# A change to a kernel

A Trainium2 kernel in Tile. Each change is traced through the code before it is run; then its result is given, and at the end why.

## The inputs

From the reference program:

~~~python
kernel_name = 'mk_cond_seq_d4_seqx_r2_1ec00c'
~~~

The reference program's inputs, by name, type and shape:

~~~text
x: float32 [8, 512, 512]
condB_dt: float32 [8]
itok_B_34_63: int32 [8]
fside_Bx16xSxS_0: float32 [8, 16, 512, 512]
itok_B_0_7: int32 [8]
condB_safetyscore: float32 [8]
mask_Bx1xSxS_bk0: bool [8, 1, 512, 512]
L0_cond_A_grid: float32 [2, 512, 512]
L0_cond_B_grid: float32 [3, 512, 512]
L1_cond_W_ada: float32 [512, 1024]
L1_cond_b_ada: float32 [1024]
L1_cond_Wq: float32 [512, 512]
L1_cond_bq: float32 [512]
L1_cond_Wk: float32 [512, 512]
L1_cond_bk: float32 [512]
L1_cond_Wv: float32 [512, 512]
L1_cond_bv: float32 [512]
L1_cond_Wo: float32 [512, 512]
L1_cond_bo: float32 [512]
L1_cond_W1: float32 [512, 2048]
L1_cond_b1: float32 [2048]
L1_cond_W2: float32 [2048, 512]
L1_cond_b2: float32 [512]
L1_cond_g2: float32 [512]
L1_cond_beta2: float32 [512]
L2_cond_Wi: float32 [8, 512, 2048]
L2_cond_bi: float32 [8, 2048]
L2_cond_Wo: float32 [8, 2048, 512]
L2_cond_bo: float32 [8, 512]
L2_cond_gamma: float32 [8, 512]
L2_cond_beta: float32 [8, 512]
L3_cond_U: float32 [512, 32]
L3_cond_V: float32 [512, 32]
L3_cond_safety_bias: float32 [512]
L3_cond_gate_w1: float32 [128, 512]
L3_cond_gate_b1: float32 [128]
L3_cond_gate_w2: float32 [1, 128]
L3_cond_gate_b2: float32 [1]
L3_cond_resp_w: float32 [512, 32]
L3_cond_resp_b: float32 [512]
~~~

## The kernel

This version passes the check below. Parts that the changes do not touch are left out, as marked.

~~~python
import math
from contextlib import ExitStack
import numpy as np
import concourse.bass as bass
import concourse.tile as tile
from concourse import mybir
from concourse.masks import make_identity
from concourse._compat import with_exitstack
F32 = mybir.dt.float32
BF16 = mybir.dt.bfloat16
I32 = mybir.dt.int32
U8 = mybir.dt.uint8
# ... lines 13 to 15 left out
PSUM = bass.MemoryType.PSUM
NB = 8
S = 512
D = 512
P = 128
R = 4
NH = 16
HD = 32
FF = 2048
NJ = FF // P
KC = D // P
RK = 32
NEG = -1.0e30
QSCALE = 1.0 / math.sqrt(HD)
# ... lines 30 to 35 stand in the diff
    const = ctx.enter_context(tc.tile_pool(name="const", bufs=1))
    small = ctx.enter_context(tc.tile_pool(name="small", bufs=4))
    xp = ctx.enter_context(tc.tile_pool(name="xp", bufs=1))
    ident = const.tile([P, P], F32, name="ident")
    make_identity(nc, ident)
    mhalf = const.tile([P, R], F32, name="mhalf")
    nc.gpsimd.memset(mhalf, -0.5)
    phalf = const.tile([P, 1], F32, name="phalf")
    nc.gpsimd.memset(phalf, 0.5)
    sc1 = const.tile([P, KC, NB], F32, name="sc1")
    shift = const.tile([P, KC, NB], F32, name="shift")
    eidx = const.tile([1, NB], I32, name="eidx")
    nc.sync.dma_start(eidx, a["eidx"][None, :])
    sigs = const.tile([P, NB], F32, name="sigs")
    nc.sync.dma_start(sigs, a["safety"][None, :].to_broadcast([P, NB]))
    nc.scalar.activation(sigs, sigs, AF.Sigmoid)
    xt = [xp.tile([P, R, D], F32, name=f"x{b}", tag=f"x{b}") for b in range(NB)]
# ... lines 53 to 58 left out
    def layernorm(dst, src, eps, tag, pin=lambda i: i):
        n = len(src)
        st = small.tile([P, n, 6], F32, name=f"{tag}_st", tag=f"{tag}_st")
        mv = small.tile([P, n, 2], F32, name=f"{tag}_mv", tag=f"{tag}_mv")
        for r in range(n):
            pin(nc.vector.bn_stats(st[:, r, :], src[r]))
            pin(nc.vector.bn_aggr(mv[:, r, :], st[:, r, :]))
        rs = rstd_of(mv[:, :, 1], eps, n, tag, pin)
        for r in range(n):
            pin(
                nc.vector.tensor_scalar(
                    dst[r], src[r], mv[:, r, 0:1], rs[:, r : r + 1], ALU.subtract, ALU.mult
                )
            )
    with tc.tile_pool(name="emb", bufs=1) as ep, tc.tile_pool(name="emb_ps", bufs=1, space=PSUM) as eps_:
# ... lines 74 to 113 left out
        for m in range(KC):
            nc.vector.tensor_scalar(sc1[:, m, :], pe[:, m, :], bada[:, m : m + 1], 1.0, ALU.add, ALU.add)
            nc.vector.tensor_scalar(shift[:, m, :], pe[:, KC + m, :], bada[:, KC + m : KC + m + 1], None, ALU.add)
    grid_stage(tc, a, const, small, xt, layernorm, ident)
    io = ctx.enter_context(tc.tile_pool(name="io", bufs=1))
    g2 = const.tile([P, 2, KC], F32, name="g2")
    nc.scalar.dma_start(g2[:, 0, :], a["g2"])
    nc.scalar.dma_start(g2[:, 1, :], a["beta2"])
# ... lines 122 to 129 stand in the diff
    nc.sync.dma_start(t, a["W1"].rearrange("(k p) f -> p k f", p=P)[:, :, g * D : (g + 1) * D])
def load_w2(nc, t, a, g):
    nc.sync.dma_start(t, a["W2"][g * D : (g + 1) * D, :].rearrange("(j p) d -> p j d", p=P))
def grid_stage(tc, a, const, small, xt, layernorm, ident):
    nc = tc.nc
    with ExitStack() as ctx:
        cp = ctx.enter_context(tc.tile_pool(name="coef", bufs=1))
        ihalf = cp.tile([P, P], F32, name="ihalf")
        nc.gpsimd.tensor_scalar_mul(ihalf, ident, 0.5)
# ... lines 139 to 145 left out
        b2 = cp.tile([P, R + 2, D], F32, name="b2")
# ... lines 147 to 185 left out
        with tc.tile_pool(name="raw", bufs=1) as rp:
# ... lines 187 to 189 left out
            b1 = rp.tile([P, R, D], F32, name="b1")
# ... lines 191 to 201 left out
        with tc.tile_pool(name="edge", bufs=1) as gp:
# ... lines 203 to 236 left out
            s1 = gp.tile([n, D], F32, name="s1")
# ... lines 238 to 248 left out
        wp = ctx.enter_context(tc.tile_pool(name="l0", bufs=1))
        ps = ctx.enter_context(tc.tile_pool(name="l0_ps", bufs=2, space=PSUM))
        for b in range(NB):
# ... lines 252 to 255 left out
            def add(w, rows, first=False, last=False):
                for r in range(R):
                    nc.tensor.matmul(acc[r], lhsT=w, rhs=rows(r), start=first, stop=last)
# ... lines 259 to 276 left out
            add(ident, lambda r: ga[:, r, 0:512])
            add(ident, lambda r: gb[:, r, 1:513], last=True)
            x = xt[b]
# ... lines 280 to 282 left out
                )
            nc.scalar.activation(x, x, AF.Relu)
            nc.sync.dma_start(x[0:1, 0, :], xe[b : b + 1, :])
# ... lines 286 to 292 stand in the diff
        pp = ctx.enter_context(tc.tile_pool(name="ap", bufs=2))
        ps = ctx.enter_context(tc.tile_pool(name="a_ps", bufs=1, space=PSUM))
        pin = tc.keep_in_program_order
        def mm(out, lhsT, rhs, start, stop):
            pin(nc.tensor.matmul(out, lhsT=lhsT, rhs=rhs, start=start, stop=stop))
        def tp(out, src):
            pin(nc.tensor.transpose(out, src, ident))
# ... lines 300 to 308 left out
        bo = wp.tile([P, D], F32, name="bo")
# ... lines 310 to 323 left out
        def x1_in(b, c):
            tr = ps.tile([P, R, P], F32, name=f"xtr_{b}_{c}", tag="tr", bufs=2)
            for r in range(R):
                tp(tr[:, r, :], xt[b][:, r, c * P : (c + 1) * P])
            t = io.tile([P, S], F32, name=f"x1_{b}_{c}", tag="x1", bufs=4)
# ... lines 329 to 336 left out
            tr = ps.tile([P, KC, P], F32, name=f"xb_{b}_{r}", tag="tr", bufs=2)
# ... lines 338 to 364 left out
        def k_block(b, c):
            pr = ps.tile([P, S], F32, name=f"pk_{b}_{c}", tag="m")
            half = block(
# ... lines 368 to 374 left out
        def v_block(b, m):
            pr = ps.tile([P, D], F32, name=f"pv_{b}_{m}", tag="m")
            half = block(
# ... lines 378 to 383 left out
            t = io.tile([P, D], F32, name=f"v_{b}_{m}", tag=f"v{m}", bufs=2)
            pin(nc.scalar.copy(t, pr))
            vs[b, m] = t
        def o_block(b, r, tag="m"):
            o = ps.tile([P, D], F32, name=f"o_{b}_{r}", tag=tag)
            half = block(
                o, lambda k: cts[b, k][:, r * P : (r + 1) * P], lambda k: w["Wo"][:, k, :]
            )
# ... lines 392 to 402 stand in the diff
            for r in range(R):
                pin(nc.vector.bn_stats(st[:, r, :], xt[0][:, r, :]))
                pin(nc.vector.bn_aggr(mv[:, r, :], st[:, r, :]))
            v = small.tile([P, R], F32, name="h0_v", tag="h0_v", bufs=1)
            pin(nc.vector.tensor_scalar(v, mv[:, :, 1], LN_EPS, None, ALU.add))
            rs = small.tile([P, R], F32, name="h0_r", tag="h0_r", bufs=1)
            pin(nc.gpsimd.tensor_tensor(rs, v, mhalf, ALU.pow))
# ... lines 410 to 416 stand in the diff
                    ALU.subtract, ALU.mult,
# ... lines 418 to 424 stand in the diff
            pin(
                nc.vector.tensor_scalar(
                    hT0[c], tr.rearrange("f r p -> f (r p)"), g2[:, 0, c : c + 1],
                    g2[:, 1, c : c + 1], ALU.mult, ALU.add,
# ... lines 429 to 462 left out
        bias, ss, sums = {}, {}, {}
# ... lines 464 to 516 left out
                tr = ps.tile([P, KC, P], F32, name=f"tr_{b}_{c}_{r}_{h}", tag="tr", bufs=2)
# ... lines 518 to 525 left out
                ctxs[b, c] = ps.tile([P, R, P], F32, name=f"ctx_{b}_{c}", tag="ctx")
# ... lines 527 to 539 left out
            rw = pp.tile([P, 4, HD], F32, name=f"rw_{b}_{c}_{r}", tag="rw", bufs=4)
# ... lines 541 to 543 left out
            rb = ps.tile([P, R, P], F32, name=f"rb_{b}_{c}", tag="tr", bufs=2)
# ... lines 545 to 574 left out
        for i in range(n + 2):
            now = units[i] if i < n else None
# ... lines 577 to 582 left out
            for u in range(2):
                if old:
                    turned(*old, u)
                if now:
                    softmax(*now, u)
                next(jobs, None)
            drain(jobs)
            if pair and two[2] == R - 1:
                divide(two[0], two[1])
            if old:
# ... lines 593 to 662 stand in the diff
        def inverse_norm(n2):
            d = small.tile([n, 1], F32, name="gs_d", tag="gs_d")
            pin(nc.gpsimd.tensor_tensor(d, n2, phalf[:n], ALU.pow))
            pin(nc.vector.tensor_scalar(d, d, GS_EPS, None, ALU.add))
            r = small.tile([n, 1], F32, name="gs_r", tag="gs_r")
            pin(nc.vector.reciprocal(r, d))
            return r
        def gs_a(i):
            qb = ap.tile([n, D], F32, name=f"qb_{i}", tag="qb", bufs=1)
            for o in (0, RK):
                pin(
                    nc.gpsimd.dma_start(
                        qb[o : o + RK, :], qm[o + i : o + i + 1, None, :].to_broadcast([1, RK, D])
                    )
                )
            qbs[i] = qb
        def gs_b(i):
            qb = qbs.pop(i)
            n2 = square(qb, qb, "gn")
            dot = square(qm, qb, "gd")
            r = inverse_norm(n2)
            al = small.tile([n, 1], F32, name=f"al_{i}", tag="gs_al")
            pin(nc.vector.tensor_scalar(al, dot, r, r, ALU.mult, ALU.mult))
            pin(nc.vector.tensor_tensor(al, al, below[:, i : i + 1], ALU.mult))
            pin(nc.vector.scalar_tensor_tensor(qm, qb, al, qm, ALU.mult, ALU.add))
            if i + 1 < RK:
# ... lines 689 to 947 stand in the diff
    sel = np.zeros((2 * RK, RK, 2 * RK), np.float32)
    below = np.zeros((2 * RK, RK), np.float32)
    for i in range(RK):
        sel[i, i, :RK] = 1.0
        sel[RK + i, i, RK:] = 1.0
        below[i + 1 : RK, i] = -1.0
        below[RK + i + 1 :, i] = -1.0
# ... lines 955 to 962 left out
def lay_out(i):
    def columns(v):
        return v.reshape(-1, P).T
    x, A, B = i["x"], i["L0_cond_A_grid"], i["L0_cond_B_grid"]
# ... lines 967 to 1022 left out
~~~

## The check

Each version is built for the chip and then run in the instruction-level simulator with its race detector on. The run must end, and the outputs must be finite and agree with the reference within bounds. A version can fail by a data race, a semaphore race, a deadlock, NaN or inf, wrong values, a read of memory that it has not written, or a refusal by the build. The simulator fills memory that was never written with NaN and refuses most reads of bytes that still belong to an earlier tile. Tile gives a tile its slot at its first write; tiles of one tag take their slots in the order in which the code first writes them, while other ready work may be reordered; a deadlock over slots is found when the kernel is built.

## Change 1, to the kernel above

~~~diff
--- before.py
+++ after.py
@@ -30,6 +30,8 @@
 LN_EPS = 1e-5
 LN_EPS2 = 1e-12
 GS_EPS = 1e-8
+HOME_I = (1, 2, 3, 4)
+HOME_O = (5, 6, 0, 7)
 @with_exitstack
 def fused_kernel(ctx: ExitStack, tc: tile.TileContext, a: dict):
     nc = tc.nc
@@ -122,8 +124,10 @@
     b1 = const.tile([P, NJ], F32, name="b1")
     nc.scalar.dma_start(b1, a["b1"])
     wl3 = const.tile([P, KC, RK], F32, name="wl3")
-    first = attention_stage(tc, a, small, xt, ident, sc1, shift, io, g2, mhalf)
-    mlp_stage(tc, a, small, io, xt, ident, eidx, sigs, layernorm, phalf, wl3, g2, b1, first)
+    dram = ctx.enter_context(tc.tile_pool(name="x1_dram", bufs=1, space=bass.MemoryType.DRAM))
+    x1d = [dram.tile([P, R, D], F32, name=f"x1d_{b}") for b in range(NB)]
+    first = attention_stage(tc, a, small, xp, xt, x1d, ident, sc1, shift, io, g2, mhalf)
+    mlp_stage(tc, a, small, xp, io, x1d, ident, eidx, sigs, layernorm, phalf, wl3, g2, b1, first)
 def w8(pool, name):
     return pool.tile([P, KC, D], F32, name=name, tag="w8", bufs=4)
 def load_w1(nc, t, a, g):
@@ -286,7 +290,7 @@
             nc.sync.dma_start(x[P - 1 : P, R - 1, :], xe[NB + b : NB + b + 1, :])
             rows = [x[:, r, :] for r in range(R)]
             layernorm(rows, rows, LN_EPS, "ln0")
-def attention_stage(tc, a, small, xt, ident, sc1, shift, io, g2, mhalf):
+def attention_stage(tc, a, small, xp, xt, x1d, ident, sc1, shift, io, g2, mhalf):
     nc = tc.nc
     with ExitStack() as ctx:
         wp = ctx.enter_context(tc.tile_pool(name="aw", bufs=1))
@@ -392,11 +396,19 @@
             yield half(0)
             yield half(1)
             pin(nc.vector.tensor_tensor(xt[b][:, r, :], o, xt[b][:, r, :], ALU.add))
-        head, h0, hT0 = {}, {}, {}
-        def head_weights():
-            for n in ("w1_0", "w2_0", "w1_1"):
-                head[n] = w8(io, n)
-                (load_w1 if n[1] == "1" else load_w2)(nc, head[n], a, int(n[3]))
+        head, h0, hT0, wi0, wo0 = {}, {}, {}, {}, {}
+        def head_load(t):
+            if t < 8 and t % 2 == 0:
+                g = t // 2
+                wi0[g] = xp.tile([P, KC, D], F32, name=f"w1_{g}", tag=f"x{HOME_I[g]}", bufs=1)
+                load_w1(nc, wi0[g], a, g)
+            elif t in (9, 11, 13, 16):
+                g = (9, 11, 13, 16).index(t)
+                wo0[g] = xp.tile([P, KC, D], F32, name=f"w2_{g}", tag=f"x{HOME_O[g]}", bufs=1)
+                load_w2(nc, wo0[g], a, g)
+            elif t == 15:
+                head["x"] = w8(io, "x_0")
+                nc.sync.dma_start(head["x"], x1d[0])
         def head_stats():
             st = small.tile([P, R, 6], F32, name="h0_st", tag="h0_st", bufs=1)
             mv = small.tile([P, R, 2], F32, name="h0_mv", tag="h0_mv", bufs=1)
@@ -410,7 +422,7 @@
             head["mv"], head["rs"] = mv, rs
         def head_norm(r):
             mv, rs = head["mv"], head["rs"]
-            h0[r] = io.tile([P, D], F32, name=f"h0_{r}", tag="x1", bufs=4)
+            h0[r] = io.tile([P, D], F32, name=f"h0_{r}", tag=f"v{r}", bufs=2)
             pin(
                 nc.vector.tensor_scalar(
                     h0[r], xt[0][:, r, :], mv[:, r, 0:1], rs[:, r : r + 1],
@@ -418,7 +430,7 @@
                 )
             )
         def head_turn(c):
-            hT0[c] = io.tile([P, S], F32, name=f"hT0_{c}", tag=f"v{c}", bufs=2)
+            hT0[c] = io.tile([P, S], F32, name=f"hT0_{c}", tag="x1", bufs=4)
             tr = ps.tile([P, R, P], F32, name=f"h0tr_{c}", tag="tr", bufs=2)
             for r in range(R):
                 tp(tr[:, r, :], h0[r][:, c * P : (c + 1) * P])
@@ -593,70 +605,49 @@
                 inverse(*old)
             if i + 3 < n:
                 load_bias(*units[i + 3])
-            if now == (NB - 1, 0, 2):
-                head_weights()
+            if now and now[0] == NB - 1:
+                head_load(4 * now[1] + now[2])
+            if now and now[0] and now[1:] == (2, 1):
+                nc.sync.dma_start(x1d[now[0] - 1], xt[now[0] - 1])
             if i + 2 < n:
                 add_mask(*units[i + 2])
             if i + 1 < n:
                 scores(*units[i + 1])
         for r in range(R):
             drain(o_block(NB - 1, r, ("m", "s0", "s1", "s2")[r]))
-        head["w2_1"] = w8(io, "w2_1")
-        load_w2(nc, head["w2_1"], a, 1)
-        return head, hT0
-def mlp_units(nc, ps, ap, hT, w1, b1, func, w2, hooks, tag, rows=range(R)):
-    lo, n = rows[0] * P, len(rows) * P
-    y = {r: ps.tile([P, D], F32, name=f"y_{tag}_{r}", tag=f"y{r}", bufs=1) for r in rows}
-    acts = {}
-    def second(j):
-        for r in rows:
-            nc.tensor.matmul(
-                y[r], lhsT=acts[j][:, r * P - lo : (r + 1) * P - lo], rhs=w2(j),
-                start=(j == 0), stop=(j == NJ - 1),
-            )
-    for j in range(NJ):
-        for emit in hooks.get(j, []):
-            emit()
-        u = ps.tile([P, n], F32, name=f"u_{tag}_{j}", tag="u")
-        for k in range(KC):
-            nc.tensor.matmul(
-                u, lhsT=w1(j, k), rhs=hT[k][:, lo : lo + n], start=(k == 0), stop=(k == KC - 1)
-            )
-        acts[j] = ap.tile([P, n], F32, name=f"act_{tag}_{j}", tag="act", bufs=3)
-        nc.scalar.activation(acts[j], u, func, bias=b1[:, j : j + 1])
-        if j:
-            second(j - 1)
-    second(NJ - 1)
-    return y
-def mlp_stage(tc, a, small, io, xt, ident, eidx, sigs, layernorm, phalf, wl3, g2, b1, first):
+        nc.sync.dma_start(x1d[NB - 1], xt[NB - 1])
+        head_load(16)
+        return wi0, wo0, head["x"], hT0
+def mlp_stage(tc, a, small, xp, io, x1d, ident, eidx, sigs, layernorm, phalf, wl3, g2, b1, first):
     nc = tc.nc
+    H = 256
+    NG = 4
+    pin = tc.keep_in_program_order
     with ExitStack() as ctx:
         wp = ctx.enter_context(tc.tile_pool(name="fw", bufs=1))
         ap = ctx.enter_context(tc.tile_pool(name="fa", bufs=2))
         ps = ctx.enter_context(tc.tile_pool(name="f_ps", bufs=2, space=PSUM))
-        def home(g, name):
-            if g < 2:
-                return w8(io, name)
-            return wp.tile([P, KC, D], F32, name=name, tag="w", bufs=4)
-        head, hT0 = first
-        w1, w2 = [head["w1_0"], head["w1_1"]], [head["w2_0"], head["w2_1"]]
-        for g in (2, 3):
-            w1.append(home(g, f"w1_{g}"))
-            load_w1(nc, w1[g], a, g)
-            w2.append(home(g, f"w2_{g}"))
-            load_w2(nc, w2[g], a, g)
-        b2 = wp.tile([P, D], F32, name="b2row")
-        nc.scalar.dma_start(b2, a["b2"][None, :].to_broadcast([P, D]))
+        dp = ctx.enter_context(tc.tile_pool(name="x2_dram", bufs=1, space=bass.MemoryType.DRAM))
+        x2d = [dp.tile([P, R, D], F32, name=f"x2d_{b}") for b in range(NB)]
+        def mm(out, lhsT, rhs, start, stop):
+            pin(nc.tensor.matmul(out, lhsT=lhsT, rhs=rhs, start=start, stop=stop))
+        def tp(out, src, idn=ident):
+            pin(nc.tensor.transpose(out, src, idn))
+        def add(out, x, y, op=ALU.add):
+            pin(nc.vector.tensor_tensor(out, x, y, op))
+        def gadd(out, x, y, op=ALU.add):
+            pin(nc.gpsimd.tensor_tensor(out, x, y, op))
+        def quad(t, i, j):
+            return t[:, 2 * i : 2 * i + 2, H * j : H * j + H]
         n = 2 * RK
         qm = wp.tile([n, D], F32, name="qm")
-        nc.scalar.dma_start(qm[0:RK, :], a["UT"])
-        nc.scalar.dma_start(qm[RK:n, :], a["VT"])
+        nc.gpsimd.dma_start(qm[0:RK, :], a["UT"])
+        nc.gpsimd.dma_start(qm[RK:n, :], a["VT"])
         below = wp.tile([n, RK], F32, name="below")
-        nc.scalar.dma_start(below, a["c_below"])
+        nc.gpsimd.dma_start(below, a["c_below"])
         qbs = {}
-        pin = tc.keep_in_program_order
         def square(src, other, tag):
-            junk = ap.tile([n, D], F32, name=f"junk_{tag}", tag="junk", bufs=1)
+            junk = ap.tile([n, D], F32, name=f"junk_{tag}", tag="tmp", bufs=4)
             s = small.tile([n, 1], F32, name=f"{tag}_s", tag=f"{tag}_s")
             pin(nc.vector.tensor_tensor_reduce(junk, src, other, 1.0, 0.0, ALU.mult, ALU.add, s))
             return s
@@ -689,259 +680,434 @@
                 gs_a(i + 1)
         def low_rank():
             r = inverse_norm(square(qm, qm, "gn"))
-            nc.vector.tensor_scalar(qm, qm, r, None, ALU.mult)
+            pin(nc.vector.tensor_scalar(qm, qm, r, None, ALU.mult))
             tr = ps.tile([P, KC, n], F32, name="qtr", tag="tr")
             for c in range(KC):
-                nc.tensor.transpose(tr[:, c, :], qm[:, c * P : (c + 1) * P], ident[:n, :n])
-            qd = ap.tile([P, KC, n], F32, name="qd", tag="qd", bufs=1)
-            nc.vector.tensor_copy(qd, tr)
+                tp(tr[:, c, :], qm[:, c * P : (c + 1) * P], ident[:n, :n])
+            qd = ap.tile([P, KC, n], F32, name="qd", tag="qb", bufs=1)
+            pin(nc.vector.tensor_copy(qd, tr))
             pg = ps.tile([RK, RK], F32, name="pg", tag="tr")
             for c in range(KC):
-                nc.tensor.matmul(
-                    pg, lhsT=qd[:, c, RK:n], rhs=qd[:, c, RK:n], start=(c == 0), stop=(c == KC - 1)
-                )
-            g = ap.tile([RK, RK], F32, name="gram", tag="gram", bufs=1)
-            nc.vector.tensor_copy(g, pg)
+                mm(pg, qd[:, c, RK:n], qd[:, c, RK:n], c == 0, c == KC - 1)
+            g = small.tile([RK, RK], F32, name="gram", tag="gram", bufs=1)
+            pin(nc.vector.tensor_copy(g, pg))
             ph = ps.tile([RK, RK], F32, name="ph", tag="tr")
-            nc.tensor.matmul(ph, lhsT=g, rhs=qm[0:RK, 0:RK], start=True, stop=True)
-            h = ap.tile([RK, RK], F32, name="hmat", tag="hmat", bufs=1)
-            nc.vector.tensor_copy(h, ph)
+            mm(ph, g, qm[0:RK, 0:RK], True, True)
+            h = small.tile([RK, RK], F32, name="hmat", tag="hmat", bufs=1)
+            pin(nc.vector.tensor_copy(h, ph))
             pw = ps.tile([P, KC, RK], F32, name="pw", tag="tr")
             for c in range(KC):
-                nc.tensor.matmul(
-                    pw[:, c, :], lhsT=qm[0:RK, c * P : (c + 1) * P], rhs=h, start=True, stop=True
-                )
-            nc.vector.tensor_copy(wl3, pw)
-        hs, hTs = {}, {0: hT0}
-        def add_b2(b):
-            pin(
-                nc.gpsimd.tensor_tensor(
-                    xt[b], xt[b], b2[:, None, :].to_broadcast([P, R, D]), ALU.add
-                )
-            )
-        def norm(b):
-            h = [io.tile([P, D], F32, name=f"h_{b}_{r}", tag="x1", bufs=4) for r in range(R)]
-            layernorm(h, [xt[b][:, r, :] for r in range(R)], LN_EPS, "ln1", pin)
-            hs[b] = h
-            add_b2(b)
-        def turn(b):
-            h, hT = hs.pop(b), []
-            for c in range(KC):
-                t = io.tile([P, S], F32, name=f"hT_{b}_{c}", tag=f"v{c}", bufs=2)
-                tr = ps.tile([P, R, P], F32, name=f"htr_{b}_{c}", tag="tr")
-                for r in range(R):
-                    nc.tensor.transpose(tr[:, r, :], h[r][:, c * P : (c + 1) * P], ident)
+                mm(pw[:, c, :], qm[0:RK, c * P : (c + 1) * P], h, True, True)
+            pin(nc.vector.tensor_copy(wl3, pw))
+        b2 = ap.tile([P, D], F32, name="b2row", tag="bo_e", bufs=1)
+        nc.gpsimd.dma_start(b2, a["b2"][None, :].to_broadcast([P, D]))
+        gw1 = wp.tile([P, KC, P], F32, name="gw1")
+        nc.gpsimd.dma_start(gw1, a["gw1T"].rearrange("(k p) m -> p k m", p=P))
+        gb1 = wp.tile([P, 1], F32, name="gb1")
+        nc.gpsimd.dma_start(gb1, a["gb1"])
+        gw2c = wp.tile([P, 1], F32, name="gw2c")
+        nc.gpsimd.dma_start(gw2c, a["gw2T"])
+        gw2 = wp.tile([P, P], F32, name="gw2")
+        gb2 = wp.tile([P, 1], F32, name="gb2")
+        nc.gpsimd.dma_start(gb2, a["gb2"][None, :].to_broadcast([P, 1]))
+        rw = wp.tile([P, D], F32, name="rw")
+        for r in range(R):
+            nc.gpsimd.dma_start(rw[r * RK : (r + 1) * RK, :], a["respT"])
+        rb = wp.tile([P, D], F32, name="rb")
+        nc.gpsimd.dma_start(rb, a["resp_b"][None, :].to_broadcast([P, D]))
+        sb = ap.tile([P, D], F32, name="sb", tag="qb", bufs=1)
+        nc.gpsimd.dma_start(sb, a["safety_bias"][None, :].to_broadcast([P, D]))
+        ones = wp.tile([P, P], F32, name="ones")
+        def constants():
+            pin(nc.vector.tensor_copy(gw2, gw2c.to_broadcast([P, P])))
+            add(rb, rb, sb)
+            pin(nc.gpsimd.memset(ones, 0.0))
+            for r in range(R):
+                pin(nc.gpsimd.memset(ones[r * RK : r * RK + 1, :], 1.0))
+        NQ = 2 * NB
+        wis, wos, xs, bts, tbs, wss, extra = {}, {}, {}, {}, {}, {}, {}
+        wis[0], wos[0], xs[0], bts[0] = first
+        def expert(q):
+            e = nc.sync.value_load(eidx[0:1, q - NB : q - NB + 1], min_val=0, max_val=7)
+            return bass.ds(e, 1)
+        def load_wi(q, g):
+            t = xp.tile([P, KC, D], F32, name=f"wi_{q}_{g}", tag=f"x{HOME_I[g]}", bufs=1)
+            if q < NB:
+                load_w1(nc, t, a, g)
+            else:
+                nc.sync.dma_start(
+                    t,
+                    a["Wi"][expert(q), :, g * D : (g + 1) * D].rearrange(
+                        "o (k p) f -> p (o k) f", p=P
+                    ),
+                )
+            wis.setdefault(q, {})[g] = t
+        def load_wo(q):
+            one = expert(q) if q >= NB else None
+            wos[q] = {}
+            for g in range(NG):
+                t = xp.tile([P, KC, D], F32, name=f"wo_{q}_{g}", tag=f"x{HOME_O[g]}", bufs=1)
+                if q < NB:
+                    load_w2(nc, t, a, g)
+                else:
+                    nc.sync.dma_start(
+                        t,
+                        a["Wo_e"][one, g * D : (g + 1) * D, :].rearrange(
+                            "o (j p) d -> p (o j) d", p=P
+                        ),
+                    )
+                wos[q][g] = t
+        def load_extra(q):
+            one = expert(q)
+            bi = ap.tile([P, NJ], F32, name=f"bi_{q}", tag="bi")
+            nc.sync.dma_start(bi, a["bi"][one].rearrange("o p j -> p (o j)"))
+            rows = []
+            for n_, bufs in (("bo_e", 1), ("gamma", 2), ("beta", 2)):
+                t = ap.tile([P, D], F32, name=f"{n_}_{q}", tag=n_, bufs=bufs)
+                nc.sync.dma_start(t, a[n_][one, :].to_broadcast([P, D]))
+                rows.append(t)
+            cols = ap.tile([P, 2, KC], F32, name=f"cols_{q}", tag="cols")
+            for i, n_ in enumerate(("gamma", "beta")):
+                nc.sync.dma_start(
+                    cols[:, i, :], a[n_][one, :].rearrange("o (k p) -> p (o k)", p=P)
+                )
+            extra[q] = bi, rows, cols
+        def load_x(q):
+            xs[q] = w8(io, f"x_{q}")
+            nc.sync.dma_start(xs[q], x1d[q] if q < NB else x2d[q - NB])
+        def add_row(q):
+            row = b2 if q < NB else extra[q][1][0]
+            gadd(xs[q], xs[q], row[:, None, :].to_broadcast([P, R, D]))
+        hs = {}
+        def norm(q):
+            h = [ap.tile([P, D], F32, name=f"h_{q}_{r}", tag="tmp", bufs=4) for r in range(R)]
+            layernorm(h, [xs[q][:, r, :] for r in range(R)], LN_EPS, "ln1", pin)
+            hs[q] = h
+        def turn(q, c):
+            t = io.tile([P, S], F32, name=f"bt_{q}_{c}", tag="x1", bufs=4)
+            tr = ps.tile([P, R, P], F32, name=f"btr_{q}_{c}", tag="tr")
+            for r in range(R):
+                src = hs[q][r] if q < NB else xs[q][:, r, :]
+                tp(tr[:, r, :], src[:, c * P : (c + 1) * P])
+            trv = tr.rearrange("f r p -> f (r p)")
+            if q < NB:
                 pin(
                     nc.vector.tensor_scalar(
-                        t, tr.rearrange("f r p -> f (r p)"), g2[:, 0, c : c + 1],
-                        g2[:, 1, c : c + 1], ALU.mult, ALU.add,
+                        t, trv, g2[:, 0, c : c + 1], g2[:, 1, c : c + 1], ALU.mult, ALU.add
                     )
                 )
-                hT.append(t)
-            hTs[b] = hT
-        gw1 = wp.tile([P, KC, P], F32, name="gw1")
-        nc.scalar.dma_start(gw1, a["gw1T"].rearrange("(k p) m -> p k m", p=P))
-        gb1 = wp.tile([P, 1], F32, name="gb1")
-        nc.scalar.dma_start(gb1, a["gb1"])
-        gw2c = wp.tile([P, 1], F32, name="gw2c")
-        nc.scalar.dma_start(gw2c, a["gw2T"])
-        gw2 = wp.tile([P, P], F32, name="gw2")
-        nc.vector.tensor_copy(gw2, gw2c.to_broadcast([P, P]))
-        gb2 = wp.tile([P, 1], F32, name="gb2")
-        nc.scalar.dma_start(gb2, a["gb2"][None, :].to_broadcast([P, 1]))
-        rw = wp.tile([P, D], F32, name="rw")
-        for r in range(R):
-            nc.scalar.dma_start(rw[r * RK : (r + 1) * RK, :], a["respT"])
-        rb = wp.tile([P, D], F32, name="rb")
-        nc.scalar.dma_start(rb, a["resp_b"][None, :].to_broadcast([P, D]))
-        sb = ap.tile([P, D], F32, name="sb", tag="bo_e")
-        nc.scalar.dma_start(sb, a["safety_bias"][None, :].to_broadcast([P, D]))
-        nc.vector.tensor_tensor(rb, rb, sb, ALU.add)
-        ones = wp.tile([P, P], F32, name="ones")
-        nc.gpsimd.memset(ones, 0.0)
-        for r in range(R):
-            nc.gpsimd.memset(ones[r * RK : r * RK + 1, :], 1.0)
-        weights = {}
-        def load(b):
-            e = nc.sync.value_load(eidx[0:1, b : b + 1], min_val=0, max_val=7)
-            one = bass.ds(e, 1)
-            bi = ap.tile([P, NJ], F32, name=f"bi_{b}", tag="bi")
-            nc.sync.dma_start(bi, a["bi"][one].rearrange("o p j -> p (o j)"))
-            rows = []
-            for n in ("bo_e", "gamma", "beta"):
-                t = ap.tile([P, D], F32, name=f"{n}_{b}", tag=n)
-                nc.sync.dma_start(t, a[n][one, :].to_broadcast([P, D]))
-                rows.append(t)
-            cols = ap.tile([P, 2, KC], F32, name=f"cols_{b}", tag="cols")
-            for i, n in enumerate(("gamma", "beta")):
-                nc.sync.dma_start(cols[:, i, :], a[n][one, :].rearrange("o (k p) -> p (o k)", p=P))
-            wi, wo = [], []
-            for g in range(4):
-                wi.append(home(g, f"wi_{b}_{g}"))
-                nc.sync.dma_start(
-                    wi[g],
-                    a["Wi"][one, :, g * D : (g + 1) * D].rearrange("o (k p) f -> p (o k) f", p=P),
-                )
-                wo.append(home(g, f"wo_{b}_{g}"))
-                nc.sync.dma_start(
-                    wo[g],
-                    a["Wo_e"][one, g * D : (g + 1) * D, :].rearrange("o (j p) d -> p (o j) d", p=P),
-                )
-            weights[b] = bi, wi, wo, rows, cols
-        xT = {}
-        def expert_turn(b):
-            xT[b] = []
-            for c in range(KC):
-                t = io.tile([P, S], F32, name=f"xT_{b}_{c}", tag=f"v{c}", bufs=2)
-                tr = ps.tile([P, R, P], F32, name=f"etr_{b}_{c}", tag="tr")
-                for r in range(R):
-                    nc.tensor.transpose(tr[:, r, :], xt[b][:, r, c * P : (c + 1) * P], ident)
-                nc.vector.tensor_copy(t, tr.rearrange("f r p -> f (r p)"))
-                xT[b].append(t)
-            bo = weights[b][3][0]
-            nc.gpsimd.tensor_tensor(xt[b], xt[b], bo[:, None, :].to_broadcast([P, R, D]), ALU.add)
+            else:
+                pin(nc.scalar.copy(t, trv))
+            bts.setdefault(q, {})[c] = t
+        def b_quads(q):
+            def b(i, k, j):
+                return bts[q][2 * i + k][:, H * j : H * j + H]
+            t1, t2, t4 = (
+                ap.tile([P, 2, H], F32, name=f"tb{i}_{q}", tag=f"tb{i}", bufs=1) for i in range(3)
+            )
+            for k in range(2):
+                add(t1[:, k, :], b(0, k, 1), b(0, k, 0), ALU.subtract)
+                add(t2[:, k, :], b(1, k, 1), t1[:, k, :], ALU.subtract)
+                add(b(0, k, 1), b(1, k, 1), b(0, k, 1), ALU.subtract)
+                add(t4[:, k, :], b(1, k, 0), t2[:, k, :], ALU.subtract)
+            tbs[q] = {
+                "B00": lambda k: b(0, k, 0), "B10": lambda k: b(1, k, 0),
+                "B11": lambda k: b(1, k, 1), "T3": lambda k: b(0, k, 1),
+                "T1": lambda k: t1[:, k, :], "T2": lambda k: t2[:, k, :],
+                "T4": lambda k: t4[:, k, :],
+            }
+        def w_quads(q, g, f):
+            w = wis[q][g]
+            A = {(i, j): quad(w, j, i) for i in range(2) for j in range(2)}
+            s1, s2, s4 = (
+                ap.tile([P, 2, H], F32, name=f"ws{i}_{q}_{g}", tag="ws", bufs=6) for i in (1, 2, 4)
+            )
+            f(s1, A[1, 0], A[1, 1])
+            f(s2, s1, A[0, 0], ALU.subtract)
+            f(A[1, 0], A[0, 0], A[1, 0], ALU.subtract)
+            f(s4, A[0, 1], s2, ALU.subtract)
+            wss[q, g] = {
+                "A00": A[0, 0], "A01": A[0, 1], "A11": A[1, 1], "S3": A[1, 0],
+                "S1": s1, "S2": s2, "S4": s4,
+            }
+        L1 = (("A00", "B00"), ("A01", "B10"), ("S2", "T2"), ("S3", "T3"), ("S1", "T1"),
+              ("A11", "T4"), ("S4", "B11"))
+        def run(q, hooks):
+            def go(s):
+                for f in hooks.get(s, []):
+                    f()
+            func = AF.Gelu_apprx_sigmoid if q < NB else AF.Gelu
+            bi = b1 if q < NB else extra[q][0]
+            x = xs[q]
+            acts, ss = {}, {}
+            def act_quad(g, i, j):
+                return acts[g][:, 2 * j : 2 * j + 2, H * i : H * i + H]
+            def s13(g):
+                ss[g] = io.tile([P, 2, H], F32, name=f"s_{q}_{g}", tag=f"v{g}", bufs=2)
+                add(ss[g], act_quad(g, 1, 0), act_quad(g, 1, 1))
+                add(act_quad(g, 1, 0), act_quad(g, 0, 0), act_quad(g, 1, 0), ALU.subtract)
+            for g in range(NG):
+                acts[g] = ap.tile([P, KC, D], F32, name=f"act_{q}_{g}", tag=f"act{g}", bufs=1)
+                out = {
+                    (i, j): acts[g][:, 2 * i : 2 * i + 2, H * j : H * j + H]
+                    for i in range(2) for j in range(2)
+                }
+                def gelu(i):
+                    for k in (2 * i, 2 * i + 1):
+                        j = 4 * g + k
+                        pin(
+                            nc.scalar.activation(
+                                acts[g][:, k, :], acts[g][:, k, :], func, bias=bi[:, j : j + 1]
+                            )
+                        )
+                p = []
+                for m, (an, bn) in enumerate(L1):
+                    go(7 * g + m)
+                    A, B = wss[q, g][an], tbs[q][bn]
+                    u = ps.tile([P, 2, H], F32, name=f"u_{q}_{g}_{m}", tag="u", bufs=6)
+                    for i in range(2):
+                        for k in range(2):
+                            mm(
+                                u[:, i, :], A[:, k, i * P : (i + 1) * P], B(k),
+                                i == 0 and k == 0, i == 1 and k == 1,
+                            )
+                    p.append(u)
+                    if m == 0:
+                        u1 = ap.tile([P, 2, H], F32, name=f"u1_{q}_{g}", tag="tmp", bufs=4)
+                        pin(nc.scalar.copy(u1, p[0]))
+                    elif m == 1:
+                        add(out[0, 0], p[1], u1)
+                    elif m == 2:
+                        u2 = ap.tile([P, 2, H], F32, name=f"u2_{q}_{g}", tag="tmp", bufs=4)
+                        add(u2, p[2], u1)
+                        if g:
+                            s13(g - 1)
+                    elif m == 3:
+                        u3 = ap.tile([P, 2, H], F32, name=f"u3_{q}_{g}", tag="tmp", bufs=4)
+                        add(u3, p[3], u2)
+                    elif m == 4:
+                        add(out[1, 1], p[4], u3)
+                        add(u2, p[4], u2)
+                    elif m == 5:
+                        add(out[1, 0], p[5], u3)
+                        gelu(1)
+                    elif m == 6:
+                        add(out[0, 1], p[6], u2)
+                        gelu(0)
+            wo, ts = wos[q], {}
+            tvs = extra["t", q]
+            def second(s, A, B, bank, start, each=None):
+                for g in range(NG):
+                    go(s + g)
+                    if s == 28 and g == 2:
+                        s13(NG - 1)
+                    for i in range(2):
+                        for m in range(2):
+                            mm(
+                                bank[:, m, :], A(g)[:, i, m * P : (m + 1) * P], B(g)[:, i, :],
+                                start and g == 0 and i == 0 and m == 0, g == NG - 1 and i == 1 and m == 1,
+                            )
+                    if each:
+                        each(g)
+            def bank(n_):
+                return ps.tile([P, 2, H], F32, name=f"y_{q}_{n_}", tag="u", bufs=6)
+            def x_add(i, j, t):
+                o = quad(x, i, j)
+                add(o, t, o)
+            def b(i, j):
+                return lambda g: quad(wo[g], i, j)
+            X = bank("X")
+            second(28, lambda g: act_quad(g, 0, 0), b(0, 0), X, True)
+            x_add(0, 0, X)
+            Y = bank("Y")
+            def t2s2(g):
+                gadd(tvs[g], quad(wo[g], 1, 1), tvs[g], ALU.subtract)
+                add(ss[g], ss[g], act_quad(g, 0, 0), ALU.subtract)
+            second(32, lambda g: ss[g], lambda g: tvs[g], Y, True, t2s2)
+            x_add(1, 1, Y)
+            Z = bank("Z")
+            def t4s4(g):
+                gadd(quad(wo[g], 1, 0), quad(wo[g], 1, 0), tvs[g], ALU.subtract)
+                add(act_quad(g, 0, 1), act_quad(g, 0, 1), ss[g], ALU.subtract)
+            second(36, lambda g: act_quad(g, 0, 1), b(1, 0), Z, True, t4s4)
+            x_add(0, 0, Z)
+            second(40, lambda g: ss[g], lambda g: tvs[g], X, False)
+            x_add(0, 1, X)
+            second(44, lambda g: act_quad(g, 0, 1), b(1, 1), Y, False)
+            x_add(0, 1, Y)
+            second(48, lambda g: act_quad(g, 1, 0), b(0, 1), X, False)
+            x_add(1, 1, X)
+            x_add(1, 0, X)
+            W = bank("W")
+            second(52, lambda g: act_quad(g, 1, 1), b(1, 0), W, True)
+            x_add(1, 0, W)
+        def t13(q, g):
+            w = wos[q][g]
+            t = io.tile([P, 2, H], F32, name=f"t_{q}_{g}", tag=f"v{g}", bufs=2)
+            gadd(t, quad(w, 0, 1), quad(w, 0, 0), ALU.subtract)
+            gadd(quad(w, 0, 1), quad(w, 1, 1), quad(w, 0, 1), ALU.subtract)
+            extra.setdefault(("t", q), {})[g] = t
         outs = {}
-        def tail_norm(b, rows):
-            if b not in outs:
-                outs[b] = dict(
-                    o=ap.tile([P, R, D], F32, name=f"o_{b}", tag="o", bufs=1),
-                    ft=ap.tile([P, P], F32, name=f"ft_{b}", tag="ft"),
-                    pooled=[],
-                )
-            o, gamma = outs[b]["o"], weights[b][3][1]
-            xs = [xt[b][:, r, :] for r in rows]
-            layernorm(xs, xs, LN_EPS2, "ln2")
-            m = slice(rows[0], rows[-1] + 1)
-            nc.vector.tensor_tensor(
-                o[:, m, :], xt[b][:, m, :], gamma[:, None, :].to_broadcast([P, len(rows), D]),
-                ALU.mult,
-            )
-        def tail_turn(b, rows):
-            cols = weights[b][4]
-            pooled = small.tile([P, KC], F32, name=f"pool_{b}_{rows[0]}", tag="pool")
-            outs[b]["pooled"].append(pooled)
-            n = len(rows)
-            ys = []
-            for c in range(KC):
-                tr = ps.tile([P, n, P], F32, name=f"ytr_{b}_{rows[0]}_{c}", tag="tr")
+        def tail_norm(q, rows):
+            if q not in outs:
+                outs[q] = dict(
+                    ft=ap.tile([P, P], F32, name=f"ft_{q}", tag="ft"), pooled=[],
+                )
+            v = [xs[q][:, r, :] for r in rows]
+            layernorm(v, v, LN_EPS2, "ln2", pin)
+        def tail_gamma(q, rows):
+            gamma = extra[q][1][1]
+            m = xs[q][:, rows[0] : rows[-1] + 1, :]
+            pin(
+                nc.vector.tensor_tensor(
+                    m, m, gamma[:, None, :].to_broadcast([P, len(rows), D]), ALU.mult
+                )
+            )
+        def tail_turn(q, rows, cs):
+            cols = extra[q][2]
+            t = outs[q]
+            if cs[0] == 0:
+                t["sum"] = small.tile([P, KC], F32, name=f"pool_{q}_{rows[0]}", tag="pool")
+                t["pooled"].append(t["sum"])
+                t["ys"] = {}
+            n_ = len(rows)
+            for c in cs:
+                tr = ps.tile([P, n_, P], F32, name=f"ytr_{q}_{rows[0]}_{c}", tag="tr")
                 for i, r in enumerate(rows):
-                    nc.tensor.transpose(tr[:, i, :], xt[b][:, r, c * P : (c + 1) * P], ident)
-                ys.append(io.tile([P, n, P], F32, name=f"yT_{b}_{rows[0]}_{c}", tag="x1", bufs=4))
-                nc.scalar.activation(
-                    ys[c], tr, AF.Identity, bias=cols[:, 1, c : c + 1], scale=cols[:, 0, c : c + 1],
-                    accum_out=pooled[:, c : c + 1],
-                )
-            pf = ps.tile([P, P], F32, name=f"pf_{b}_{rows[0]}", tag="tr")
+                    tp(tr[:, i, :], xs[q][:, r, c * P : (c + 1) * P])
+                y = ap.tile([P, n_, P], F32, name=f"yT_{q}_{rows[0]}_{c}", tag="tmp", bufs=4)
+                pin(
+                    nc.scalar.activation(
+                        y, tr, AF.Identity, bias=cols[:, 1, c : c + 1],
+                        scale=cols[:, 0, c : c + 1], accum_out=t["sum"][:, c : c + 1],
+                    )
+                )
+                t["ys"][c] = y
+        def tail_feats(q, rows):
+            ys = outs[q]["ys"]
+            pf = ps.tile([P, P], F32, name=f"pf_{q}_{rows[0]}", tag="tr")
             for c in range(KC):
                 for i, r in enumerate(rows):
-                    nc.tensor.matmul(
-                        pf[r * RK : (r + 1) * RK, :], lhsT=wl3[:, c, :], rhs=ys[c][:, i, :],
-                        start=(c == 0), stop=(c == KC - 1),
+                    mm(
+                        pf[r * RK : (r + 1) * RK, :], wl3[:, c, :], ys[c][:, i, :],
+                        c == 0, c == KC - 1,
                     )
             m = slice(rows[0] * RK, (rows[-1] + 1) * RK)
-            nc.vector.tensor_copy(outs[b]["ft"][m, :], pf[m, :])
-        def gate(b):
-            pooled = outs[b]["pooled"]
+            pin(nc.vector.tensor_copy(outs[q]["ft"][m, :], pf[m, :]))
+        def gate(q):
+            pooled = outs[q]["pooled"]
             if len(pooled) > 1:
-                nc.vector.tensor_tensor(pooled[0], pooled[0], pooled[1], ALU.add)
-            pg = ps.tile([P, 1], F32, name=f"pg_{b}", tag="tr")
+                add(pooled[0], pooled[0], pooled[1])
+            pg = ps.tile([P, 1], F32, name=f"pg_{q}", tag="tr")
             for c in range(KC):
-                nc.tensor.matmul(
-                    pg, lhsT=gw1[:, c, :], rhs=pooled[0][:, c : c + 1],
-                    start=(c == 0), stop=(c == KC - 1),
-                )
-            h1 = small.tile([P, 1], F32, name=f"h1_{b}", tag="h1")
-            nc.vector.tensor_scalar(h1, pg, 1.0 / S, gb1, ALU.mult, ALU.add)
-            nc.vector.tensor_scalar(h1, h1, 0.0, None, ALU.max)
-            pz = ps.tile([P, 1], F32, name=f"pz_{b}", tag="tr")
-            nc.tensor.matmul(pz, lhsT=gw2, rhs=h1, start=True, stop=True)
-            st = small.tile([P, 1], F32, name=f"st_{b}", tag="st")
-            nc.scalar.activation(st, pz, AF.Sigmoid, bias=gb2)
-            nc.vector.tensor_tensor(st, st, sigs[:, b : b + 1], ALU.mult)
-            outs[b]["st"] = st
-        def add_beta(b):
-            o, st, beta = outs[b]["o"], outs[b]["st"], weights[b][3][2]
-            nc.vector.scalar_tensor_tensor(beta, rb, st, beta, ALU.mult, ALU.add)
-            nc.gpsimd.tensor_tensor(o, o, beta[:, None, :].to_broadcast([P, R, D]), ALU.add)
-        def tail_out(b):
-            t = outs.pop(b)
-            o, ft, st = t["o"], t["ft"], t["st"]
-            last = b == NB - 1
-            for r in range(R):
-                po = ps.tile([P, D], F32, name=f"po_{b}_{r}", tag="u" if last and r % 2 else "tr")
+                mm(pg, gw1[:, c, :], pooled[0][:, c : c + 1], c == 0, c == KC - 1)
+            h1 = small.tile([P, 1], F32, name=f"h1_{q}", tag="h1")
+            pin(nc.vector.tensor_scalar(h1, pg, 1.0 / S, gb1, ALU.mult, ALU.add))
+            pin(nc.vector.tensor_scalar(h1, h1, 0.0, None, ALU.max))
+            outs[q]["h1"] = h1
+        def strength(q):
+            pz = ps.tile([P, 1], F32, name=f"pz_{q}", tag="tr")
+            mm(pz, gw2, outs[q]["h1"], True, True)
+            st = small.tile([P, 1], F32, name=f"st_{q}", tag="st")
+            pin(nc.scalar.activation(st, pz, AF.Sigmoid, bias=gb2))
+            add(st, st, sigs[:, q - NB : q - NB + 1], ALU.mult)
+            outs[q]["st"] = st
+        def add_beta(q):
+            x, st, beta = xs[q], outs[q]["st"], extra[q][1][2]
+            pin(nc.vector.scalar_tensor_tensor(beta, rb, st, beta, ALU.mult, ALU.add))
+            gadd(x, x, beta[:, None, :].to_broadcast([P, R, D]))
+        def tail_out(q, rows):
+            t = outs[q]
+            x, ft, st = xs[q], t["ft"], t["st"]
+            last = q == NQ - 1
+            for r in rows:
+                po = ps.tile(
+                    [P, D], F32, name=f"po_{q}_{r}", tag="u" if last else "tr",
+                    bufs=6 if last else 2,
+                )
                 m = slice(r * RK, (r + 1) * RK)
-                nc.tensor.matmul(po, lhsT=ft[m, :], rhs=rw[m, :], start=True, stop=not last)
+                mm(po, ft[m, :], rw[m, :], True, not last)
                 if last:
-                    nc.tensor.matmul(po, lhsT=ones[m, :], rhs=rb[m, :], start=False, stop=True)
-                nc.vector.scalar_tensor_tensor(o[:, r, :], po, st, o[:, r, :], ALU.mult, ALU.add)
-                if last and r % 2:
+                    mm(po, ones[m, :], rb[m, :], False, True)
+                pin(
+                    nc.vector.scalar_tensor_tensor(x[:, r, :], po, st, x[:, r, :], ALU.mult, ALU.add)
+                )
+                if r % 2:
                     nc.sync.dma_start(
-                        a["out"][b].rearrange("(p r) f -> p r f", r=R)[:, r - 1 : r + 1, :],
-                        o[:, r - 1 : r + 1, :],
+                        a["out"][q - NB].rearrange("(p r) f -> p r f", r=R)[:, r - 1 : r + 1, :],
+                        x[:, r - 1 : r + 1, :],
                     )
-            if not last:
-                nc.gpsimd.dma_start(a["out"][b].rearrange("(p r) f -> p r f", r=R), o)
-        def at(hooks, j, f, *args):
-            hooks.setdefault(j, []).append(lambda: f(*args))
-        add_b2(0)
+        def at(hooks, s, f, *args):
+            hooks.setdefault(s, []).append(lambda: f(*args))
+        w_quads(0, 0, add)
+        b_quads(0)
+        w_quads(0, 1, gadd)
         gs_a(0)
-        for b in range(NB):
+        for q in range(NQ):
             hooks = {}
-            if b == NB - 1:
-                at(hooks, 1, load, 0)
-                at(hooks, 10, expert_turn, 0)
-            for s, j in enumerate((3, 6, 9, 13)):
-                at(hooks, j, gs_b, 4 * b + s)
-            if b + 1 < NB:
-                at(hooks, 4, norm, b + 1)
-                at(hooks, 10, turn, b + 1)
-            y = mlp_units(
-                nc, ps, ap, hTs.pop(b),
-                lambda j, k: w1[j // 4][:, k, (j % 4) * P : (j % 4 + 1) * P], b1,
-                AF.Gelu_apprx_sigmoid, lambda j: w2[j // 4][:, j % 4, :], hooks, f"f{b}",
-            )
-            for r in range(R):
-                pin(nc.vector.tensor_tensor(xt[b][:, r, :], y[r], xt[b][:, r, :], ALU.add))
-        every = range(R)
-        for b in range(NB):
-            hooks = {}
-            last = b == NB - 1
-            if b == 0:
-                at(hooks, 2, low_rank)
-            else:
-                at(hooks, 2, tail_norm, b - 1, every)
-                at(hooks, 6, tail_turn, b - 1, every)
-                at(hooks, 8, gate, b - 1)
-                at(hooks, 9, add_beta, b - 1)
-                at(hooks, 12, tail_out, b - 1)
-            if not last:
-                at(hooks, 1, load, b + 1)
-                at(hooks, 10, expert_turn, b + 1)
-            bi, wi, wo = weights[b][:3]
-            for rows in (range(0, 2), range(2, 4)) if last else (every,):
-                if rows[0]:
-                    hooks = {}
-                    at(hooks, 2, tail_norm, b, range(0, 2))
-                    at(hooks, 6, tail_turn, b, range(0, 2))
-                y = mlp_units(
-                    nc, ps, ap, xT[b],
-                    lambda j, k: wi[j // 4][:, k, (j % 4) * P : (j % 4 + 1) * P], bi,
-                    AF.Gelu, lambda j: wo[j // 4][:, j % 4, :], hooks, f"e{b}_{rows[0]}", rows,
-                )
-                for r in rows:
-                    nc.vector.tensor_tensor(xt[b][:, r, :], y[r], xt[b][:, r, :], ALU.add)
-        b = NB - 1
-        o, beta = outs[b]["o"], weights[b][3][2]
-        nc.gpsimd.tensor_tensor(
-            o[:, 0:2, :], o[:, 0:2, :], beta[:, None, :].to_broadcast([P, 2, D]), ALU.add
-        )
-        tail_norm(b, range(2, 4))
-        tail_turn(b, range(2, 4))
-        nc.vector.tensor_tensor(
-            o[:, 2:4, :], o[:, 2:4, :], beta[:, None, :].to_broadcast([P, 2, D]), ALU.add
-        )
-        gate(b)
-        tail_out(b)
+            nx = q + 1 if q + 1 < NQ else None
+            if q:
+                at(hooks, 0, load_wo, q)
+            if nx:
+                if nx >= NB:
+                    at(hooks, 0, load_extra, nx)
+                at(hooks, 2, load_x, nx)
+                for g in range(NG):
+                    at(hooks, 7 * (g + 1), load_wi, nx, g)
+            if 1 <= q <= NB:
+                at(hooks, 4, lambda q=q: nc.sync.dma_start(x2d[q - 1], xs[q - 1]))
+            at(hooks, 2, add_row, q)
+            at(hooks, 7, w_quads, q, 2, gadd)
+            at(hooks, 14, w_quads, q, 3, gadd)
+            for g in range(NG):
+                at(hooks, 18 + 2 * g, t13, q, g)
+            if nx:
+                if nx < NB:
+                    at(hooks, 33, norm, nx)
+                for c in range(KC):
+                    at(hooks, 41 + 2 * c, turn, nx, c)
+                at(hooks, 50, b_quads, nx)
+                at(hooks, 46, w_quads, nx, 0, gadd)
+                at(hooks, 50, w_quads, nx, 1, gadd)
+            if q < NB:
+                for i, s in enumerate((4, 18, 30, 53)):
+                    at(hooks, s, gs_b, 4 * q + i)
+            if q == 0:
+                at(hooks, 10, constants)
+            if q == NB:
+                at(hooks, 1, low_rank)
+            elif q > NB:
+                every = range(R)
+                o = q - 1
+                at(hooks, 8, tail_norm, o, every)
+                for c in range(KC):
+                    at(hooks, 29 + 2 * c, tail_turn, o, every, [c])
+                at(hooks, 37, tail_gamma, o, every)
+                at(hooks, 38, tail_feats, o, every)
+                at(hooks, 39, gate, o)
+                at(hooks, 40, strength, o)
+                at(hooks, 42, add_beta, o)
+                for r in range(R):
+                    at(hooks, 50 + r, tail_out, o, [r])
+            if q == NQ - 1:
+                half = range(0, 2)
+                at(hooks, 49, tail_norm, q, half)
+                for c in range(KC):
+                    at(hooks, 51 + c, tail_turn, q, half, [c])
+                at(hooks, 55, tail_feats, q, half)
+                at(hooks, 55, tail_gamma, q, half)
+            run(q, hooks)
+        q, half = NQ - 1, range(2, 4)
+        x, beta = xs[q], extra[q][1][2]
+        gadd(x[:, 0:2, :], x[:, 0:2, :], beta[:, None, :].to_broadcast([P, 2, D]))
+        tail_norm(q, half)
+        tail_turn(q, half, range(KC))
+        tail_feats(q, half)
+        tail_gamma(q, half)
+        add(x[:, 2:4, :], x[:, 2:4, :], beta[:, None, :].to_broadcast([P, 2, D]))
+        gate(q)
+        strength(q)
+        tail_out(q, range(R))
 def shape_constants():
     half = D // 2
     f = np.exp(np.arange(half, dtype=np.float32) * np.float32(-math.log(10000.0) / (half - 1)))
~~~

### Trace

1. The diff, hunk by hunk.
- Constants: `HOME_I` and `HOME_O` map weight groups onto the tags x0 to x7.
- Body: adds DRAM tiles `x1d` and passes `xp` and `x1d` to both stages.
- Attention head: `head_load` puts W1 and W2 groups in the `x{..}` tags and `x_0` in `w8`; `h0` moves to `v{r}`, `hT0` to `x1`.
- Unit loop: a store of `xt[b-1]` at (b,2,1), and `head_load` at t = 0..15, then 16.
- MLP setup: `mlp_units` goes; `junk` moves to `tmp`, `qd` to `qb`, `sb` to `qb` with bufs=1, `b2` to `bo_e`; constant loads go to the gpsimd queue.
- MLP compute: a seven-product scheme with tags `ws`, `tb0..2`, `act0..3`, and PSUM `u` (6 bufs) and `tr` (2 bufs).
- Tail: split into smaller hooks, with x updated in place and `x2d` in DRAM.

2. Head loads. Taking t = 4·now[1]+now[2]: t=0,2,4,6 fill x1..x4, t=9 fills x5, t=11 x6, t=13 x0, and 16 fills x7. `x1d[5]` is stored at (6,2,1), and `x1d[6]` at (7,2,1), which is t=9, before x6 is rewritten at t=11. `x1d[7]` is stored before `head_load(16)`. Is `xt[b-1]` final at (b,2,1)? That depends on when the `o_block(b-1, r)` jobs run, and those lines are left out. The same goes for `head_norm` taking `v{r}` slots from batch 6. Both stay open.

3. Layer-one algebra. `A[i,j]` is `quad(w, j, i)`, so contraction half j and feature half i. The code forms S1 = A10+A11, S2 = S1−A00, S3 = A00−A10 and S4 = A01−S2. On the other side T1 = B01−B00, T2 = B11−T1, T3 = B11−B01 and T4 = B10−T2. The outputs are P0+P1; u3 + S1T1; u3 + A11T4; u2 + S1T1 + S4B11. Expanding gives the four ordinary products. In-place order: `t1` and `t2` are read from b(0,k,1) and b(1,k,1) before b(0,k,1) becomes T3. This is sound.

4. PSUM groups in `u`. The tile is [128,2,256] fp32, 2048 bytes, one bank. Start is set only for i=0,k=0. The PSUM page says that this clears the bits of the whole bank, so i=1,k=0 overwrites and i=1,k=1 accumulates. `tr` takes 2 banks and `u` 6, eight in all. X, Y, Z and W need four of the six `u` slots, and late products with start False keep adding to X and Y, while VectorE has read the partial sums. The page allows a synchronised read in the middle of a group. X gets (0,0), then (0,1), then (1,1) and (1,0) as cumulative sums, matching U1, U2 and U3. Closed.

5. `ws`, six slots, three per group. Groups 0 and 1 are written before the loop. Group 2 comes at step 7, after steps 0..6 used group 0; group 3 comes at step 14; the next q's groups come at 46 and 50, after step 27. Every release lies earlier in program order. No cycle here.

6. `x1`: `bt` for q+1 starts at step 41, while `bts[q]` is last read at step 27. `w8`: x tiles of q−1, q and q+1 are alive within four slots. Both are fine.

7. Now the tag `qb`, which is given to three kinds of tile, all with bufs=1. In code order the first is
`sb = ap.tile([P, D], F32, name="sb", tag="qb", bufs=1)`
written at once by `nc.gpsimd.dma_start(sb, ...)`. The second is `qb_0`, from `gs_a(0)`, called before `for q in range(NQ)`:
`qb = ap.tile([n, D], F32, name=f"qb_{i}", tag="qb", bufs=1)`.
Is `sb` dead by then? Its only reader is in `constants`: `add(rb, rb, sb)`. That function is called only through `at(hooks, 10, constants)` at q = 0. So `qb_0` cannot get its slot until the addition of step 10 has run.

8. Does anything before step 10 need `qb_0`? The schedule for q = 0 has `for i, s in enumerate((4, 18, 30, 53)): at(hooks, s, gs_b, 4 * q + i)`. So `gs_b(0)` runs at step 4, which is g=0, m=4. It pops `qbs[0]` and calls `square(qb, qb, "gn")` and `square(qm, qb, "gd")`. Each emits `pin(nc.vector.tensor_tensor_reduce(...))` reading `qb_0`. Step 10 is g=1, m=3, so it is emitted later.

9. Could the scheduler move the step-10 addition ahead? `add` is `pin(nc.vector.tensor_tensor(out, x, y, op))`, and `pin` is `tc.keep_in_program_order`. The squares of step 4 are pinned on the same engine, so the addition stays behind them. The circle is:
- DMA into `qb_0` waits for the single slot held by `sb`;
- that slot is released only after `add(rb, rb, sb)`;
- that addition follows, by pin, the square of step 4;
- that square needs the DMA into `qb_0`.

10. Could the slot be won in the other order? Tiles of one tag are first written in code order, and the write of `sb` stands above `gs_a(0)`, so `sb` has it first. Could another slot be used? The pool `fa` defaults to 2, but both calls give bufs=1. Could `constants` be reached elsewhere? No other call is printed. The earlier version had `sb` in `bo_e`, with its addition emitted unpinned at once, so this circle is new.

11. The neighbouring case: `b2` in `bo_e`, bufs=1, is followed by `bo_e_8` in `load_extra(8)`, hooked at q = 7, step 0. `b2` is last read by `add_row(7)` at step 2. The `bo_e_8` load is an unpinned sync DMA, and its first need is `add_row(8)`, after that read. It merely waits. `qd` in `qb` is written at q = 8, step 1, after `gs_b(31)` at q = 7, step 53, so that one also closes.

12. Space. The `fw` pool falls to about 9 KiB against about 43 before and `fa` rises to about 71 against about 32, a net rise of a few KiB. The `io` and `small` totals depend on lines left out, so the full sum cannot be formed. A refusal for space remains possible but is not shown.

13. Weighing. The timing of `o_block` and the space total are open possibilities resting on unseen lines. The circle through `qb` rests on printed lines only, and holds on every schedule that keeps the pins. The forecast is that slot allocation finds no way to place `qb_0` and a deadlock is reported during the build.

Verdict before the run: it deadlocks (chance of passing: 3 in 100).

### Result

The version deadlocked.

~~~text
DeadlockException: Deadlock detected!
Tile wi_1_1_11369 (needed by I-11370, InstDMACopy from kernel.py::134) is waiting for a slot of tag 'x2' of pool 'xp' (bufs=1); all of that tag's slots are held by w1_1_10087.
Tile wi_1_2_11456 (needed by I-11457, InstDMACopy from kernel.py::134) is waiting for a slot of tag 'x3' of pool 'xp' (bufs=1); all of that tag's slots are held by w1_2_10233.
Tile wi_1_3_11518 (needed by I-11519, InstDMACopy from kernel.py::134) is waiting for a slot of tag 'x4' of pool 'xp' (bufs=1); all of that tag's slots are held by w1_3_10387.
Tile wo_1_0_11774 (needed by I-11775, InstDMACopy from kernel.py::136) is waiting for a slot of tag 'x5' of pool 'xp' (bufs=1); all of that tag's slots are held by w2_0_10638.
Tile wo_1_1_11776 (needed by I-11777, InstDMACopy from kernel.py::136) is waiting for a slot of tag 'x6' of pool 'xp' (bufs=1); all of that tag's slots are held by w2_1_10780.
Tile wo_1_2_11778 (needed by I-11779, InstDMACopy from kernel.py::136) is waiting for a slot of tag 'x0' of pool 'xp' (bufs=1); all of that tag's slots are held by w2_2_10931.
Tile x_4_12893 (needed by I-12894, InstDMACopy from kernel.py::777) is waiting for a slot of tag 'w8' of pool 'io' (bufs=4); all of that tag's slots are held by x_0_11068, x_1_11240, x_2_11795, x_3_12344.
Tile bo_e_8_15087 (needed by I-15088, InstDMACopy from kernel.py::767) is waiting for a slot of tag 'bo_e' of pool 'fa' (bufs=1); all of that tag's slots are held by b2row_11177.
Tile wo_1_3_11780 (needed by I-11781, InstDMACopy from kernel.py::136) is waiting for a slot of tag 'x7' of pool 'xp' (bufs=1); all of that tag's slots are held by w2_3_11148.
Tile qb_0_11223 (needed by I-11224, InstDMACopy from kernel.py::665) is waiting for a slot of tag 'qb' of pool 'fa' (bufs=1); all of that tag's slots are held by sb_11195.
[cut]
~~~

## Trying a fix

Steps 7 to 9 found this circle: the message's `qb_0_11223` is its waiting tile and `sb_11195` the holder of tag 'qb', bufs=1. The other printed waits likely follow from it; the list is cut. The repair must place `constants` ahead of `gs_a(0)`.

~~~diff
--- before.py
+++ after.py
@@ -1043,4 +1043,5 @@
         b_quads(0)
         w_quads(0, 1, gadd)
+        constants()
         gs_a(0)
         for q in range(NQ):
@@ -1073,6 +1074,4 @@
                 for i, s in enumerate((4, 18, 30, 53)):
                     at(hooks, s, gs_b, 4 * q + i)
-            if q == 0:
-                at(hooks, 10, constants)
             if q == NB:
                 at(hooks, 1, low_rank)
~~~

The only reader of `sb` is now pinned ahead of the squares and needs only constant loads, so the slot of `qb_0` frees before step 4. No tile or byte is added. The printed orders of `tmp`, `ws`, `u`, `v{g}` and `w8` show no further circle. The remaining risk is a fault that the deadlock hid: the space total, sync registers for the many `value_load` calls, or wrong values in the seven-product scheme. Chance of passing: 77 in 100.

The patched version stopped with an error in the simulator.

~~~text
RuntimeError: I-11632: start=False matmul into y_0_X_11517 outside an open accumulation group in that PSUM bank (none started, already stopped, or the data belongs to another group): missing start=True?
~~~

### A second try, on top of the first

The slot circle is gone; a second fault that it hid now shows. In the message, I-11632 is a matmul and 11517 the number of bank tile `X` of q = 0. `second` sets stop at `g == NG - 1 and i == 1 and m == 1`, so `second(28, ...)` closes the group. The likely offender is the first matmul of `second(40, ..., X, False)`, whose start is never set. The change's lines at 44 (`Y`) and 48 (`X`) repeat the slip. Each product needs its own group. With starts at 40, 44 and 48, the running sums must come from VectorE: first X into four quadrants, second X into three, first Y into two. Delaying stop instead would make `x_add` read open groups, which no printed run has tested.

~~~diff
--- before.py
+++ after.py
@@ -919,5 +919,7 @@
             X = bank("X")
             second(28, lambda g: act_quad(g, 0, 0), b(0, 0), X, True)
-            x_add(0, 0, X)
+            for i in range(2):
+                for j in range(2):
+                    x_add(i, j, X)
             Y = bank("Y")
             def t2s2(g):
@@ -926,4 +928,5 @@
             second(32, lambda g: ss[g], lambda g: tvs[g], Y, True, t2s2)
             x_add(1, 1, Y)
+            x_add(0, 1, Y)
             Z = bank("Z")
             def t4s4(g):
@@ -932,9 +935,10 @@
             second(36, lambda g: act_quad(g, 0, 1), b(1, 0), Z, True, t4s4)
             x_add(0, 0, Z)
-            second(40, lambda g: ss[g], lambda g: tvs[g], X, False)
-            x_add(0, 1, X)
-            second(44, lambda g: act_quad(g, 0, 1), b(1, 1), Y, False)
+            second(40, lambda g: ss[g], lambda g: tvs[g], X, True)
+            for i, j in ((0, 1), (1, 0), (1, 1)):
+                x_add(i, j, X)
+            second(44, lambda g: act_quad(g, 0, 1), b(1, 1), Y, True)
             x_add(0, 1, Y)
-            second(48, lambda g: act_quad(g, 1, 0), b(0, 1), X, False)
+            second(48, lambda g: act_quad(g, 1, 0), b(0, 1), X, True)
             x_add(1, 1, X)
             x_add(1, 0, X)
~~~

Every `second` now opens and closes its own group. Quadrant (0,1) receives both X products of 28 and 40 and both Y products; (1,1) gets three X and the first Y; (1,0) gets three X and W. Rows 0 and 1 are complete before step 49. Six more additions per q follow program order, with no new tile. A later race, rounding beyond the bounds or another hidden fault remains possible. Chance of passing: 77 in 100.

The patched version passed the check.

The run confirms that both patches together pass the check; it was not run on a chip, and no run tested the new starts singly. The slot circle is cured; the second fault is cured for the check. Given up is the running sum of `X` and `Y` in PSUM, at six more VectorE additions per q. "Each product needs its own group" is too strong as a rule: other cures were not tried. "The repair must place `constants` ahead of `gs_a(0)`" is too strong as well: a tag of its own for `sb` would also break that circle, and was not tried.

## Why change 1 failed

Tiles of one tag take their slots in the code's order of first writes, as the check states. So in a tag with one slot the last reader of a tile must not stand, here by pins, behind work that needs the next tile. Before the change the `qb` tag held only the Gram-Schmidt tiles, each asked for after the last use of the one before.

The second run adds a rule of the simulator, as its message puts it: a matmul with start False, as this kernel issues them, must find an open accumulation group in that bank. Formerly one group filled each `y` tile, with start at `j == 0` and stop at `j == NJ - 1`, and it was read only after the stop. The Trainium skill's page "PSUM — Partial Sum Buffer" says that on trn2 the last-matmul flag has no observable effect and the written-bits stay set. So by that page the second fault is one that only the checker objects to.

On a chip. The build stops while the instructions are being ordered, so no program exists and nothing reaches a chip.

The trace in hindsight. The forecast of a deadlock was right, and by the real cause; steps 7 to 10 decided it, and the first patch removed that circle.

Step 4 called the reopened groups closed. It argued from the starts and the mid-group reads, but did not look at the stop that ends the first product into `X` and `Y`. The second run refused that.

The passing run also settles the points left open. The timing of the `x1d` stores and of `head_norm` in step 2 holds for the patched version, and the space of step 12 sufficed. In step 11, `bo_e_8` does merely wait: `load_extra` stayed at step 0 and the build ended.

To carry over. When a change puts another tile into a single-slot tag or defers the last reader of a tile there, check that nothing which must run before that reader, by pins or by data, needs the next tile of the tag. When a bank is added to later, check where its group was stopped as well as where it was started.
